# Pacing of the indirect row gathers on the Pool queue in the edge phase

A Trainium2 kernel in raw Bass, reviewed for correctness before it was run.

## The reference

~~~python
import numpy as np
import jax
import jax.numpy as jnp
def _softmax(x, axis=-1):
    return jax.nn.softmax(x, axis=axis)
def _gelu(x):
    return jax.nn.gelu(x, approximate=True)
def _silu(x):
    return jax.nn.silu(x)
def _sigmoid(x):
    return jax.nn.sigmoid(x)
def _layernorm(x, axis=-1, eps=1e-05):
    m = jnp.mean(x, axis=axis, keepdims=True)
    v = jnp.var(x, axis=axis, keepdims=True)
    return (x - m) / jnp.sqrt(v + eps)
def _scatter_add(tgt, idx, src, axis=0):
    return tgt.at[idx].add(src)
def _segment_sum(src, seg, n):
    return jax.ops.segment_sum(src, seg, n)
kernel_name = 'mk_gnn_resnorm_d2_gnn_r8_9f5202'
def setup_inputs(seed: int=0):
    np.random.seed(seed)
    _w = jnp.asarray
    def _rec_inputs():
        import jax
        import jax.numpy as jnp
        _gk = jax.random.key(seed)
        x = -0.0003713 + 1 * jax.random.normal(jax.random.fold_in(_gk, 1), (6250, 128), jnp.float32)
        src = jax.random.randint(jax.random.fold_in(_gk, 2), (200000,), 0, 6250, jnp.int32)
        dst = jnp.minimum((6250 * jax.random.uniform(jax.random.fold_in(_gk, 3), (200000,)) ** 2.0).astype(jnp.int32), 49999)
        _o = jnp.argsort(dst, stable=True)
        src = src[_o]
        dst = dst[_o]
        edge_attr_128 = jax.random.uniform(jax.random.fold_in(_gk, 12), (200000, 128), jnp.float32, 0.0, 1)
        edge_weight = jax.random.uniform(jax.random.fold_in(_gk, 13), (200000,), jnp.float32, 0.0, 4.99999)
        return (x, src, dst, edge_attr_128, edge_weight)
    x, src, dst, edge_attr_128, edge_weight = _rec_inputs()
    def _L0_gnn_setup():
        import jax, jax.numpy as jnp
        import numpy as np
        N_NODES = 12500
        N_RAND_EDGES = 200000
        D = 128
        def _graph_conv(x, W, b, src, dst, norm_src, norm_dst, n_nodes, act):
            h = x @ W
            m = h[src] * norm_src[:, None]
            agg = jax.ops.segment_sum(m, dst, num_segments=n_nodes)
            out = agg * norm_dst[:, None] + b
            return jax.nn.relu(out) if act else out
        key = jax.random.key(seed)
        k_feat, k_src, k_dst, k_w1, k_w2, k_w3 = jax.random.split(key, 6)
        feats = jax.random.normal(k_feat, (N_NODES, D), dtype=jnp.float32)
        src_r = jax.random.randint(k_src, (N_RAND_EDGES,), 0, N_NODES, dtype=jnp.int64)
        dst_r = jax.random.randint(k_dst, (N_RAND_EDGES,), 0, N_NODES, dtype=jnp.int64)
        loops = jnp.arange(N_NODES, dtype=jnp.int64)
        src = jnp.concatenate([src_r, loops])
        dst = jnp.concatenate([dst_r, loops])
        scale = 1.0 / np.sqrt(D)
        W1 = jax.random.normal(k_w1, (D, D), dtype=jnp.float32) * scale
        W2 = jax.random.normal(k_w2, (D, D), dtype=jnp.float32) * scale
        W3 = jax.random.normal(k_w3, (D, D), dtype=jnp.float32) * scale
        b1 = jnp.zeros((D,), dtype=jnp.float32)
        b2 = jnp.zeros((D,), dtype=jnp.float32)
        b3 = jnp.zeros((D,), dtype=jnp.float32)
        return {'feats': feats, 'W1': W1, 'b1': b1, 'W2': W2, 'b2': b2, 'W3': W3, 'b3': b3, 'src': src, 'dst': dst}
    _L0_gnn_all = _L0_gnn_setup()
    _L0_gnn_in = {k: v for k, v in _L0_gnn_all.items() if k in ('W1', 'b1', 'W2', 'b2', 'W3', 'b3')}
    del _L0_gnn_all
    def _L1_gnn_setup():
        import jax, jax.numpy as jnp
        import numpy as np
        IN_FEATS = 128
        OUT_FEATS = 128
        N_NODES = 2500
        N_EDGES = 80000
        R_MIN, R_MAX = (0.0, 5.0)
        LN2 = 0.6931471805599453
        def ssp(x):
            return jax.nn.softplus(x) - LN2
        key = jax.random.key(seed)
        ks = jax.random.split(key, 12)
        h = jax.random.normal(ks[0], (N_NODES, IN_FEATS), dtype=jnp.float32)
        edge_feat = jax.random.uniform(ks[1], (N_EDGES, IN_FEATS), dtype=jnp.float32)
        dist = jax.random.uniform(ks[2], (N_EDGES,), dtype=jnp.float32) * R_MAX
        src = jax.random.randint(ks[3], (N_EDGES,), 0, N_NODES)
        dst = jax.random.randint(ks[4], (N_EDGES,), 0, N_NODES)
        s = 0.1
        W1 = jax.random.normal(ks[5], (IN_FEATS, IN_FEATS), dtype=jnp.float32) * s
        b1 = jnp.zeros((IN_FEATS,), dtype=jnp.float32)
        W2 = jax.random.normal(ks[6], (IN_FEATS, IN_FEATS), dtype=jnp.float32) * s
        b2 = jnp.zeros((IN_FEATS,), dtype=jnp.float32)
        W3 = jax.random.normal(ks[7], (IN_FEATS, OUT_FEATS), dtype=jnp.float32) * s
        b3 = jnp.zeros((OUT_FEATS,), dtype=jnp.float32)
        return {'h': h, 'edge_feat': edge_feat, 'dist': dist, 'src': src, 'dst': dst, 'W1': W1, 'b1': b1, 'W2': W2, 'b2': b2, 'W3': W3, 'b3': b3}
    _L1_gnn_all = _L1_gnn_setup()
    _L1_gnn_in = {k: v for k, v in _L1_gnn_all.items() if k in ('W1', 'b1', 'W2', 'b2', 'W3', 'b3')}
    del _L1_gnn_all
    return {'x': x, 'src': src, 'dst': dst, 'edge_attr_128': edge_attr_128, 'edge_weight': edge_weight, 'L0_gnn_W1': _L0_gnn_in['W1'], 'L0_gnn_b1': _L0_gnn_in['b1'], 'L0_gnn_W2': _L0_gnn_in['W2'], 'L0_gnn_b2': _L0_gnn_in['b2'], 'L0_gnn_W3': _L0_gnn_in['W3'], 'L0_gnn_b3': _L0_gnn_in['b3'], 'L1_gnn_W1': _L1_gnn_in['W1'], 'L1_gnn_b1': _L1_gnn_in['b1'], 'L1_gnn_W2': _L1_gnn_in['W2'], 'L1_gnn_b2': _L1_gnn_in['b2'], 'L1_gnn_W3': _L1_gnn_in['W3'], 'L1_gnn_b3': _L1_gnn_in['b3']}
def reference(x, src, dst, edge_attr_128, edge_weight, L0_gnn_W1, L0_gnn_b1, L0_gnn_W2, L0_gnn_b2, L0_gnn_W3, L0_gnn_b3, L1_gnn_W1, L1_gnn_b1, L1_gnn_W2, L1_gnn_b2, L1_gnn_W3, L1_gnn_b3):
    import jax
    import jax.numpy as jnp
    def _L0_gnn_ref(feats, W1, b1, W2, b2, W3, b3, src, dst):
        import jax, jax.numpy as jnp
        import numpy as np
        N_NODES = 12500
        N_RAND_EDGES = 200000
        D = 128
        def _graph_conv(x, W, b, src, dst, norm_src, norm_dst, n_nodes, act):
            h = x @ W
            m = h[src] * norm_src[:, None]
            agg = jax.ops.segment_sum(m, dst, num_segments=n_nodes)
            out = agg * norm_dst[:, None] + b
            return jax.nn.relu(out) if act else out
        n = feats.shape[0]
        ones = jnp.ones(src.shape[0], dtype=feats.dtype)
        deg_out = jnp.clip(jax.ops.segment_sum(ones, src, num_segments=n), 1.0)
        deg_in = jnp.clip(jax.ops.segment_sum(ones, dst, num_segments=n), 1.0)
        norm_src = jax.lax.rsqrt(deg_out)[src]
        norm_dst = jax.lax.rsqrt(deg_in)
        h = _graph_conv(feats, W1, b1, src, dst, norm_src, norm_dst, n, act=True)
        h = _graph_conv(h, W2, b2, src, dst, norm_src, norm_dst, n, act=True)
        h = _graph_conv(h, W3, b3, src, dst, norm_src, norm_dst, n, act=False)
        return h
    def _L1_gnn_ref(h, edge_feat, dist, src, dst, W1, b1, W2, b2, W3, b3):
        import jax, jax.numpy as jnp
        import numpy as np
        IN_FEATS = 128
        OUT_FEATS = 128
        N_NODES = 2500
        N_EDGES = 80000
        R_MIN, R_MAX = (0.0, 5.0)
        LN2 = 0.6931471805599453
        def ssp(x):
            return jax.nn.softplus(x) - LN2
        n_nodes = h.shape[0]
        centers = jnp.linspace(R_MIN, R_MAX, IN_FEATS, dtype=jnp.float32)
        delta = (R_MAX - R_MIN) / (IN_FEATS - 1)
        coeff = -0.5 / (delta * delta)
        bf = jnp.exp(coeff * (dist[:, None] - centers[None, :]) ** 2)
        bf = ssp(bf @ W1 + b1)
        bf = ssp(bf @ W2 + b2)
        cut = jnp.where(dist < R_MAX, 0.5 * (jnp.cos(jnp.pi * dist / R_MAX) + 1.0), 0.0)
        msg = h[src] * edge_feat * bf * cut[:, None]
        agg = jax.ops.segment_prod(msg, dst, num_segments=n_nodes)
        out = ssp(agg @ W3 + b3)
        return out
    x = _layernorm(x + _L0_gnn_ref(x, L0_gnn_W1, L0_gnn_b1, L0_gnn_W2, L0_gnn_b2, L0_gnn_W3, L0_gnn_b3, src, dst), axis=-1)
    x = _layernorm(x + _L1_gnn_ref(x, edge_attr_128, edge_weight, src, dst, L1_gnn_W1, L1_gnn_b1, L1_gnn_W2, L1_gnn_b2, L1_gnn_W3, L1_gnn_b3), axis=-1)
    return x
_drawn_inputs = setup_inputs
def setup_inputs(seed=0):
    import zlib
    import numpy as np
    out = dict(_drawn_inputs(seed))
    spreads = {'L0_gnn_b1': (0.0, 0.277),
     'L0_gnn_b2': (0.0, 0.1),
     'L0_gnn_b3': (0.0, 0.1),
     'L1_gnn_b1': (0.0, 0.1),
     'L1_gnn_b2': (0.0, 0.1),
     'L1_gnn_b3': (0.0, 0.1)}
    factors = {'edge_weight': 8.0, 'L0_gnn_W1': 7.991}
    for name, (base, spread) in spreads.items():
        noise = np.random.default_rng([zlib.crc32(name.encode()), seed]).standard_normal(out[name].shape)
        drawn = base * np.exp(spread * noise) if base else spread * noise
        out[name] = jnp.asarray(drawn.astype(out[name].dtype))
    for name, factor in factors.items():
        out[name] = (out[name] * factor).astype(out[name].dtype)
    return out
~~~

## The kernel before

This version passed the check below.

Parts that the change does not touch are left out, as marked.

~~~python
import math
import numpy as np
import concourse.bass as bass
from concourse import mybir
from contextlib import ExitStack
F32 = mybir.dt.float32
BF16 = mybir.dt.bfloat16
F32R = mybir.dt.float32r
I32 = mybir.dt.int32
ALU = mybir.AluOpType
ACT = mybir.ActivationFunctionType
P = 128
N = 6250
E = 200000
D = 128
NT = -(-N // P)
NP = NT * P
CH = -(-E // P)
C4 = 4
BLK = P * C4
STREAMS = 8
SUPER = 4
PBLK = STREAMS * P
TS = SUPER * -(-E // (P * STREAMS * SUPER))
EPP = STREAMS * TS
EP = P * EPP
CT = -(-(EP // P) // P)
GS = 10
IS = 7 * GS
IH = NT * IS
SB = 490
BLOCKS = 16
S = BLOCKS * SB
ITS = S // IS
ST = -(-S // P)
SP_ = ST * P
PARTS = 2
NG7 = 7
RING = 7
WIDE = 2
NEAR = 4
NEARC = NEAR * IS
PADNODE = 8191
SRCBITS = 13
CUTOFF = 5.0
LN2 = 0.6931471805599453
SOFT_MAX = 18.0
EPS = 1e-5
DELTA = CUTOFF / (D - 1)
COEFF = -0.5 / (DELTA * DELTA)
KT = 2 * STREAMS
KW = TS // 2
KL = E - (P - 1) * EPP
SUPERS = TS // SUPER
HGRP = 4
groups = [(a, min(a + HGRP, NT)) for a in range(0, NT, HGRP)]
NG = len(groups)
assert 0 < KL < EPP and KL % SUPER == 0 and KT % 4 == 0 and TS % 2 == 0 and KW <= P
assert CH + N - 1 <= S and BLOCKS * SB == ITS * IS and NT == NG7 * NG7
def gnn(nc, x, src, dst, edge_attr, edge_weight, w1, b1, w2, b2, w3, b3, v1, c1, v2, c2, v3, c3, out):
    scratch = lambda name, shape, dt: nc.dram_tensor(name, shape, dt, kind="Internal").ap()
# ... lines 62 to 69 left out
    ONES_ROW = EP
# ... lines 71 to 73 left out
    with outer:
        sb_in = lambda stack: (lambda name, shape, dt=F32: stack.enter_context(nc.sbuf_tensor(name, shape, dt)))
        sb = sb_in(outer)
        sem = lambda name: outer.enter_context(nc.semaphore(name))
        prep_sems = []
        def psem(name):
            prep_sems.append(nc.alloc_semaphore(name=name))
# ... lines 81 to 99 left out
        psum = outer.enter_context(nc.psum_tensor("psum", [P, 8 * 512], F32))
        banks = [psum[:, 512 * i:512 * i + 512] for i in range(8)]
        x_sb = sb("x_sb", [P, NT, D])
        with ExitStack() as ph:
# ... lines 104 to 126 left out
            RTILES = 9
# ... lines 128 to 159 left out
            RB = [-(-j * 16 * IS // P) for j in range(8)]
# ... lines 161 to 164 left out
            FIRSTS = CT * (2 * P + NT + ST) + 1
# ... lines 166 to 177 left out
            first_hots = []
            for n, at in ((P, 0), (NT, P), (P, P + NT), (ST, 2 * P + NT)):
                first_hots.append(flat[:, CT * at:CT * (at + n)].rearrange("p (c n) -> p c n", n=n))
            TBANKS = 3
            fills = []
# ... lines 183 to 204 left out
            with nc.Block() as block:
# ... lines 206 to 264 left out
                @block.gpsimd
                def _(pool):
                    nc.gpsimd.memset(ones_row[:], 1.0)
                    nc.gpsimd.iota(iota_i, [[1, P]], base=0, channel_multiplier=0)
# ... lines 269 to 272 left out
                    pk_rows = pk_d.rearrange("(c e) -> c e", e=P)
                    pool.wait_ge(s_chunk, 1)
                    pool.wait_ge(s_pks, 16)
                    for j in range(7):
                        if j >= 2:
                            pool.wait_ge(s_hib, j - 1)
                        for t in range(RB[j], RB[j + 1]):
                            pool.indirect_dma_start(out=rows[:, j % 2, t - RB[j], :], out_offset=None, in_=pk_rows,
                                                    in_offset=bass.IndirectOffsetOnAxis(ap=chunk_i[:, t:t + 1], axis=0)
                                                    ).then_inc(s_row[j], 16)
                @block.vector
                def _(dve):
# ... lines 285 to 371 left out
                    def hots(i, u):
                        r, at = u % 2, bass.ds(i * (4 * IS) + u * IS, IS)
                        lo_of = lo_t[:, at].rearrange("p (g s) -> p g s", g=7)
                        nc.vector.tensor_tensor(lo_hot[:, r], lo_of.unsqueeze(2).to_broadcast([P, 7, P, GS]),
                                                rep_lo[:].unsqueeze(1).to_broadcast([P, 7, P, GS]), ALU.is_equal)
                        pairs_of = (NT + 1) // 2
                        nc.vector.tensor_tensor(hi_hot[:, r].rearrange("p s (h a) -> p s h a", a=2),
                                                hi_t[:, at, :].unsqueeze(2).to_broadcast([P, IS, pairs_of, 2]),
                                                rep_hi[:].rearrange("p (h a) -> p h a", a=2).unsqueeze(1).to_broadcast(
                                                    [P, IS, pairs_of, 2]), ALU.is_equal).then_inc(s_hots, 1)
# ... lines 382 to 582 left out
        with ExitStack() as ph:
# ... lines 584 to 622 left out
            LATE = next(t for t in range(NT) if blocks_for(t) == BLOCKS)
            assert NT - 7 < LATE < NT
            PARTS_AT = {7: 0, 8: 1, 10: 2, 12: 3, 14: 4}
            assert all(blocks_for(7 * q + 6) <= b - 1 for b, q in PARTS_AT.items())
            X_AT = {5: 0, 6: 1, 7: 2, 8: 3, 10: 4, 12: 5, 14: 6}
            LEAD = [(0, g) for g in range(5)] + [(1, g) for g in range(5)] + [(0, 5), (0, 6), (1, 5), (1, 6)]
            FIRST_DONE = LEAD.index((0, 6)) + 1
# ... lines 630 to 649 left out
            NORMS = [(7 * q, 7 * q + 7) for q in range(6)] + [(42, LATE), (LATE, NT)]
            CUTS = (0, 35, LATE, NT)
            NORMS_TO = (5, 7, 8)
            STORES = [(7 * q, 7 * q + 7) for q in range(5)] + [(35, LATE), (LATE, NT)]
# ... lines 654 to 658 left out
            with nc.Block() as block:
# ... lines 660 to 707 left out
                @block.gpsimd
                def _(pool):
                    for t in range(NT):
                        pool.indirect_dma_start(out=pairs[:, t, :], out_offset=None, in_=pair_d,
                                                in_offset=bass.IndirectOffsetOnAxis(ap=last_i[:, t:t + 1], axis=0)
                                                ).then_inc(s_pairs, 16)
                    for k in range(1, 4):
                        pool.wait_ge(s_hp, NG7 * k)
                        for t in range(NT):
                            stored = blocks_for(t)
                            if t == 0 or stored != blocks_for(t - 1):
                                for r in range(2):
                                    mine = (BLOCKS * (k - 1) + stored + 1 - r) // 2
                                    pool.wait_ge(s_hst[r], 32 * (mine + 1))
                            pool.indirect_dma_start(out=x_sb[:, t, :], out_offset=None, in_=h_d[0:stored * SB, :],
                                                    in_offset=bass.IndirectOffsetOnAxis(ap=last_i[:, t:t + 1], axis=0)
                                                    ).then_inc(s_xg[t // NG7] if t < LATE else s_xl, 16)
# ... lines 725 to 898 left out
                        nc.vector.tensor_tensor(hps[:, 7 * q:7 * q + 7, 1, :], x_sb[:, 7 * q:7 * q + 7, :],
                                                hps_f[:, 7 * q:7 * q + 7, 0, :], ALU.subtract).then_inc(s_hp, 1)
                    def last_rows():
                        dve.wait_ge(s_pairs, 16 * NT)
                        link(nc.vector.tensor_scalar(has_f[:], pairs[:, :, 1], 0.0, None, ALU.is_gt))
                        nc.vector.tensor_scalar(alt_f[:], has_f[:], float(-ONES_ROW), float(ONES_ROW), ALU.mult, ALU.add)
                        link(nc.vector.scalar_tensor_tensor(has_f[:], pairs[:, :, 0], -1.0, has_f[:], ALU.add, ALU.mult))
                        nc.vector.tensor_tensor(last_row[:], has_f[:], alt_f[:], ALU.add)
                    nc.vector.memset(halves[:], 0.5)
                    nc.vector.memset(soft_max[:], SOFT_MAX)
                    nc.vector.tensor_scalar(center[:], pcol[:], -DELTA, None, ALU.mult).then_inc(s_cst, 1)
                    dve.sem_inc(s_scan, 2)
                    def first_bias():
                        dve.wait_ge(s_v, 16 * 4)
                        nc.vector.tensor_scalar(c1_less[:], c1_sb[:], -LN2, None, ALU.add)
                        link(nc.vector.tensor_scalar(c1_turned[:], c1_sb[:], -1.0, SOFT_MAX, ALU.mult, ALU.add))
                    def layer_norm(i):
                        a, b = NORMS[i]
                        q = a // 7
                        dve.wait_ge(s_xr[q % 2], 16 * (q // 2 + 1 + q // 6))
                        gathered(dve, q, 3, b == NT)
                        nc.vector.tensor_tensor(x_sb[:, a:b, :], x_sb[:, a:b, :], x_again[:, q % 2, a - 7 * q:b - 7 * q],
                                                ALU.add).then_inc(s_ln, 1)
                        dve.wait_ge(s_ln, i + 1)
                        if i:
                            dve.wait_ge(s_bn, 2 * i)
                        for t in range(a, b):
                            last = nc.vector.bn_stats(stat[:, t - a, :], x_sb[:, t, :])
                        last.then_inc(s_bn, 1)
                        dve.wait_ge(s_bn, 2 * i + 1)
                        for t in range(a, b):
                            last = nc.vector.bn_aggr(mom[:, t, :], stat[:, t - a, :])
                        last.then_inc(s_bn, 1)
                    def reciprocals(i):
                        a, b = CUTS[i], CUTS[i + 1]
                        dve.wait_ge(s_bn, 2 * NORMS_TO[i])
                        link(nc.vector.tensor_scalar(rstd[:, a:b], mom[:, a:b, 1], EPS, None, ALU.add))
                        nc.vector.reciprocal(rstd[:, a:b], rstd[:, a:b]).then_inc(s_rv, 1)
                    def normalise(i):
                        a, b = STORES[i]
                        dve.wait_ge(s_sd, 1 + (a >= 35) + (a >= LATE))
                        for t in range(a, b):
                            last = nc.vector.tensor_scalar(x_sb[:, t, :], x_sb[:, t, :], mom[:, t, 0:1], rstd[:, t:t + 1],
                                                           ALU.subtract, ALU.mult)
                        last.then_inc(s_x1, 1)
                    scale_h(0, 0)
                    scale_h(0, 1)
                    rest_h(0, 0)
                    widen(0)
                    widen(1)
                    for n in range(3 * BLOCKS):
                        k, b = divmod(n, BLOCKS)
                        if n == 0:
                            clear_carry(0)
                            for q in range(1, NG7):
                                if q + 1 < NG7:
                                    scale_h(0, q + 1)
                                rest_h(0, q)
                                widen(q + 1)
                            first_bias()
                        for g in range(NG7):
                            lead = NG7 * b + g if k and b < 2 else -1
                            if lead in (2, 10):
                                rest_h(k, 5 if b == 0 else 6)
                            if n:
                                widen(NG7 * n + g + 1)
                            if lead == FIRST_DONE:
                                post(At(n - 1), FIRST_DONE)
                            elif g == 0 and n and not (k and b == 1):
                                post(At(n - 1))
                                if b == 0:
                                    clear_carry(k)
                            if n == 1 and g == 1:
                                dve.wait_ge(s_w, 16 * 6)
                            if lead == FIRST_DONE + 1:
                                bias_rows(k, At(n - 1))
                            elif n and g == 1 and not (k and b == 1):
                                bias_rows((n - 1) // BLOCKS, At(n - 1))
                            if lead in (1, 9):
                                scale_h(k, 5 if b == 0 else 6)
                            elif k < 2 and b in PARTS_AT and g == 2:
                                scale_h(k + 1, PARTS_AT[b])
                            elif k < 2 and b == BLOCKS - 1 and 1 <= g <= 5:
                                rest_h(k + 1, g - 1)
                            elif k == 2 and b in PARTS_AT and g == 2:
                                layer_norm(PARTS_AT[b])
                            if n == 4 and g == 3:
                                last_rows()
                            if n == 2 * BLOCKS + 14 and g == 4:
                                dve.wait_ge(s_ln, 5)
                                nc.vector.memset(x_again[:, 0, 6, :], 0.0).then_inc(s_xz, 1)
                            if n == 3 * BLOCKS - 2:
                                if g == 3:
                                    reciprocals(0)
                                elif g >= 5:
                                    normalise(g - 5)
                            if n == 3 * BLOCKS - 1:
                                if 2 <= g <= 4:
                                    normalise(g)
                                elif g == 5:
                                    layer_norm(5)
                    post(At(3 * BLOCKS - 1))
                    bias_rows(2, At(3 * BLOCKS - 1))
                    layer_norm(6)
                    reciprocals(1)
                    normalise(5)
                    layer_norm(7)
                    reciprocals(2)
                    normalise(6)
        with ExitStack() as ph:
            sbt = sb_in(ph)
            U = 4
            Q = 4
            R = 2
            V = 2
            hgat = sbt("hgat", [P, U, STREAMS, D])
            one_b = sbt("one_b", [96, P], BF16)
            c2_b = sbt("c2_b", [96, BLK], BF16)
            c2_hi, c2_mid, c2_lo = (sbt(n, [96, BLK], BF16) for n in ("c2_hi", "c2_mid", "c2_lo"))
            c2_rest = sbt("c2_rest", [96, BLK])
            rows_e = sbt("rows_e", [P, 2, STREAMS, SUPER, D])
            ef = sbt("ef", [P, 2, STREAMS, SUPER, D])
            going = sbt("going", [P, STREAMS, D])
            dist = sbt("dist4", [P, Q, PBLK])
            a1 = sbt("a14", [P, R, PBLK])
            a2 = sbt("a24", [P, V, PBLK])
            by_stream = lambda tile: tile.rearrange("p (s d) -> p s d", d=D)
            fa, fb, fixed = by_stream(a1[:, 0]), by_stream(a2[:, 0]), hgat[:, 0]
            fa_t, fb_t = dist[:, 0], dist[:, 1]
            ct = dist[:, 2:4].rearrange("p q n -> p (q n)")[:, 0:PBLK + 1]
            ps1 = [psum[:, PBLK * r:PBLK * (1 + r)] for r in range(2)]
            ps2 = [psum[:, PBLK * (2 + r):PBLK * (3 + r)] for r in range(2)]
            s_v, s_keep, s_reset, s_run = (sem(n) for n in (
                "s_edge_products", "s_kept_part", "s_reset_part", "s_step_run"))
            s_sq4, s_bas4, s_z14, s_r1, s_e14, s_l14, s_b14 = (sem(n) for n in (
                "s_squared4", "s_basis4", "s_z14", "s_r1", "s_e14", "s_l14", "s_first_softplus"))
            s_z24, s_one, s_r2, s_e24, s_l24, s_g4, s_fin = (sem(n) for n in (
                "s_z24", "s_bias_ready", "s_r2", "s_e24", "s_l24", "s_g4_ready", "s_filter_in_place"))
            s_clear, s_link4 = sem("s_pads_cleared"), sem("s_link4")
            s_di = [sem(f"s_dist4_in{r}") for r in range(Q)]
            s_ei = [sem(f"s_ef4_in{r}") for r in range(2)]
            s_gt = [sem(f"s_hgat{r}") for r in range(U)]
            s_rst = [sem(f"s_run_stored{r}") for r in range(2)]
            s_fab, s_ft, s_ftc, s_ct, s_ctt, s_fg, s_fx, s_fs = (sem(n) for n in (
                "s_factors_ready", "s_factors_turned", "s_factors_copied", "s_carries", "s_carries_turned",
                "s_fix_rows_in", "s_fix_rows_ready", "s_fix_rows_stored"))
            wt_row = wt_d.rearrange("(a b) -> a b", a=1)
            run_rows = run_d[0:EP, :].rearrange("(p s t) d -> p s (t d)", s=STREAMS, t=TS)
            stored_in = lambda r: 16 * len(range(r, SUPERS, 2))
            LASTS = [min(KL - s * TS, TS) // SUPER for s in range(-(-KL // TS))]
            with nc.Block() as block:
                @block.sync
                def _(sp):
                    def store_run(j):
                        sp.wait_ge(s_run, SUPER * (j + 1))
                        sp.dma_start(run_rows[:, :, SUPER * j * D:SUPER * (j + 1) * D],
                                     rows_e[:, j % 2].rearrange("p s t d -> p s (t d)")).then_inc(s_rst[j % 2], 16)
                    def load_dist(f):
                        if f < TS:
                            if f >= Q:
                                sp.wait_ge(s_z14, f - Q + 1)
                            sp.dma_start(dist[:, f % Q], wt_row[:, f * PBLK:(f + 1) * PBLK].to_broadcast([P, PBLK])
                                         ).then_inc(s_di[f % Q], 16)
                    def load_ef(j):
                        if j < SUPERS:
                            if j >= 2:
                                sp.wait_ge(s_fin, SUPER * (j - 1))
                            into = ef[:, j % 2].rearrange("p s t d -> p s (t d)")
                            at = slice(SUPER * j * D, SUPER * (j + 1) * D)
                            for p0, p1 in ((0, 112), (112, P - 1)):
                                sp.dma_start(into[p0:p1], ef_most[p0:p1, :, at]).then_inc(s_ei[j % 2], 16)
                            n = sum(1 for m in LASTS if j < m)
                            of_last = bass.AP(edge_attr.tensor, ((P - 1) * EPP + SUPER * j) * D,
                                              [[EPP * D, 1], [TS * D, n], [1, SUPER * D]])
                            sp.dma_start(into[P - 1:P, 0:n], of_last).then_inc(s_ei[j % 2], 16)
                    for r in range(Q):
                        load_dist(r)
                    sp.wait_ge(s_clear, 1)
                    for j in range(2):
                        load_ef(j)
                    for f in range(TS + 2):
                        load_dist(f + Q)
                        j = f // SUPER - 1
                        if f % SUPER == 2 and 0 <= j < SUPERS - 1:
                            load_ef(j + 2)
                            store_run(j)
                    store_run(SUPERS - 1)
                    for r in range(2):
                        sp.wait_ge(s_rst[r], stored_in(r))
                @block.gpsimd
                def _(pool):
                    for f in range(TS):
                        if f >= U:
                            pool.wait_ge(s_v, f - U + 1)
                        for s in range(STREAMS):
                            pool.indirect_dma_start(out=hgat[:, f % U, s, :], out_offset=None, in_=x1_d,
                                                    in_offset=bass.IndirectOffsetOnAxis(ap=edge_src[:, s, f:f + 1], axis=0)
                                                    ).then_inc(s_gt[f % U], 16)
                    pool.wait_ge(s_v, TS)
                    for r in range(2):
                        pool.wait_ge(s_rst[r], stored_in(r))
                    for s in range(STREAMS):
                        pool.indirect_dma_start(out=fixed[:, s, :], out_offset=None, in_=run_d,
                                                in_offset=bass.IndirectOffsetOnAxis(ap=e_row[:, s:s + 1], axis=0)
                                                ).then_inc(s_fg, 16)
                    pool.wait_ge(s_fx, 1)
                    for s in range(STREAMS):
                        pool.indirect_dma_start(out=run_d, out_offset=bass.IndirectOffsetOnAxis(ap=e_row[:, s:s + 1], axis=0),
                                                in_=fixed[:, s, :], in_offset=None).then_inc(s_fs, 16)
                    pool.wait_ge(s_fs, 16 * STREAMS)
                @block.scalar
                def _(act):
                    def square(f):
                        if f < TS:
                            act.wait_ge(s_di[f % Q], 16 * (f // Q + 1))
                            nc.scalar.activation(dist[:, f % Q], dist[:, f % Q], ACT.Square, bias=center[:]
                                                 ).then_inc(s_sq4, 1)
                    def gauss(f):
                        if f < TS:
                            act.wait_ge(s_sq4, f + 1)
                            nc.scalar.activation(dist[:, f % Q], dist[:, f % Q], ACT.Exp, scale=COEFF).then_inc(s_bas4, 1)
                    def rest1(f):
                        if f < TS:
                            act.wait_ge(s_z14, f + 1)
                            if f >= R:
                                act.wait_ge(s_z24, f - R + 1)
                            nc.scalar.activation(a1[:, f % R], ps1[f % 2], ACT.Relu, bias=c1_turned[:], scale=-1.0
                                                 ).then_inc(s_r1, 1)
                    def exp1(f):
                        if f < TS:
                            act.wait_ge(s_r1, f + 1)
                            nc.scalar.activation(a1[:, f % R], a1[:, f % R], ACT.Exp, bias=soft_max[:], scale=-1.0
                                                 ).then_inc(s_e14, 1)
                    def log1(f):
                        if f < TS:
                            act.wait_ge(s_e14, f + 1)
                            nc.scalar.activation(a1[:, f % R], a1[:, f % R], ACT.Ln, bias=halves[:], scale=0.5
                                                 ).then_inc(s_l14, 1)
                    def rest2(f):
                        if f >= 0:
                            act.wait_ge(s_z24, f + 1)
                            if f >= V:
                                act.wait_ge(s_g4, f - V + 1)
                            nc.scalar.activation(a2[:, f % V], ps2[f % 2], ACT.Relu, bias=soft_max[:], scale=-1.0
                                                 ).then_inc(s_r2, 1)
                    def exp2(f):
                        if f >= 0:
                            act.wait_ge(s_r2, f + 1)
                            nc.scalar.activation(a2[:, f % V], a2[:, f % V], ACT.Exp, bias=soft_max[:], scale=-1.0
                                                 ).then_inc(s_e24, 1)
                    def log2(f):
                        if f >= 0:
                            act.wait_ge(s_e24, f + 1)
                            nc.scalar.activation(a2[:, f % V], a2[:, f % V], ACT.Ln, bias=halves[:], scale=0.5
                                                 ).then_inc(s_l24, 1)
                    nc.scalar.preload_act_table_set("natural_log_exp_and_others")
                    for f in range(2):
                        square(f)
                        gauss(f)
                    for n in range(TS + 1):
                        rest1(n)
                        square(n + 2)
                        exp1(n)
                        rest2(n - 1)
                        log1(n)
                        exp2(n - 1)
                        gauss(n + 2)
                        log2(n - 1)
                @block.tensor
                def _(pe):
                    def z1(f):
                        pe.wait_ge(s_bas4, f.value(1, 1))
                        if f.reg is not None or f.const >= 2:
                            pe.wait_ge(s_b14, f.value(1, -1))
                        for a in range(0, PBLK, BLK):
                            last = nc.tensor.matmul(ps1[f.parity()][:, a:a + BLK], v1_sb[:], dist[:, f.ring(Q), a:a + BLK],
                                                    start=True, stop=True)
                        last.then_inc(s_z14, 1)
                    def z2(f):
                        z = ps2[f.parity()]
                        if f.reg is not None or f.const >= 2:
                            pe.wait_ge(s_run, f.value(1, -1))
                        for a in range(0, PBLK, BLK):
                            nc.tensor.matmul(z[:, a:a + BLK], one_b[:], c2_b[:], start=True, stop=False)
                            if a == 0:
                                pe.wait_ge(s_b14, f.value(1, 1))
                            for c in range(C4):
                                at = a + c * P
                                last = nc.tensor.matmul(z[:, at:at + D], a1[:, f.parity(), at:at + P], v2_sb[:],
                                                        start=False, stop=c == C4 - 1)
                        last.then_inc(s_z24, 1)
                    TURNS = (TS - 1 - Q) // Q
                    z1(At(0))
                    pe.wait_ge(s_one, 1)
                    for n in range(Q):
                        z1(At(n + 1))
                        z2(At(n))
                    with pe.Fori(0, TURNS) as it:
                        for h in range(Q):
                            z1(At(Q + h + 1, it, Q))
                            z2(At(Q + h, it, Q))
                    for n in range(Q * (TURNS + 1), TS):
                        if n + 1 < TS:
                            z1(At(n + 1))
                        z2(At(n))
                    pe.wait_ge(s_fab, 2)
                    for f_, of in ((fa, ps1[0]), (fb, ps1[1])):
                        for s in range(STREAMS):
                            last = nc.tensor.transpose(of[:, s * P:(s + 1) * P], f_[:, s, :], ident[:])
                    last.then_inc(s_ft, 1)
                    pe.wait_ge(s_ct, 2)
                    carry_of = ct[:, 0:PBLK].rearrange("d (p s) -> d s p", s=STREAMS)
                    for s in range(STREAMS):
                        last = nc.tensor.transpose(ps2[0][:, s * D:(s + 1) * D], carry_of[:, s, :], ident[:])
                    last.then_inc(s_ctt, 1)
                @block.vector
                def _(dve):
                    links = [0]
                    def link(ins):
                        links[0] += 1
                        ins.then_inc(s_link4, 1)
                        dve.wait_ge(s_link4, links[0])
                    rows_of = lambda f: rows_e[:, f // SUPER % 2, :, f % SUPER, :]
                    all_of = lambda tile, f: tile[:, :, f:f + 1].to_broadcast([P, STREAMS, D])
                    def first_softplus(f):
                        dve.wait_ge(s_l14, f + 1)
                        nc.vector.scalar_tensor_tensor(a1[:, f % R], ps1[f % 2], c1_less[:, 0:1], a1[:, f % R], ALU.add,
                                                       ALU.max).then_inc(s_b14, 1)
                    def larger(f):
                        z = ps2[f % 2]
                        dve.wait_ge(s_l24, f + 1)
                        nc.vector.scalar_tensor_tensor(z, z, -LN2, a2[:, f % V], ALU.add, ALU.max).then_inc(s_g4, 1)
                    def times_ef(f):
                        z, j = by_stream(ps2[f % 2]), f // SUPER
                        dve.wait_ge(s_g4, f + 1)
                        dve.wait_ge(s_ei[j % 2], 48 * (j // 2 + 1))
                        nc.vector.tensor_tensor(z, z, ef[:, j % 2, :, f % SUPER, :], ALU.mult).then_inc(s_fin, 1)
                    def products(f):
                        z = by_stream(ps2[f % 2])
                        dve.wait_ge(s_fin, f + 1)
                        dve.wait_ge(s_gt[f % U], 16 * STREAMS * (f // U + 1))
                        nc.vector.tensor_tensor(z, hgat[:, f % U], z, ALU.mult).then_inc(s_v, 1)
                    def keep(f):
                        if f:
                            dve.wait_ge(s_run, f)
                        nc.vector.tensor_tensor(going[:], rows_of(f - 1 if f else 2 * SUPER - 1), all_of(edge_same, f),
                                                ALU.mult).then_inc(s_keep, 1)
                    def reset(f):
                        dve.wait_ge(s_keep, f + 1)
                        nc.vector.tensor_tensor(going[:], going[:], all_of(edge_first, f), ALU.add).then_inc(s_reset, 1)
                    def run_on(f):
                        j = f // SUPER
                        dve.wait_ge(s_v, f + 1)
                        dve.wait_ge(s_reset, f + 1)
                        if j >= 2 and f % SUPER == 0:
                            dve.wait_ge(s_rst[j % 2], 16 * (j // 2))
                        nc.vector.tensor_tensor(rows_of(f), going[:], by_stream(ps2[f % 2]), ALU.mult).then_inc(s_run, 1)
                    nc.vector.memset(ef[96:P].rearrange("p r s t d -> p (r s t d)"), 1.0).then_inc(s_clear, 1)
                    nc.vector.memset(one_b[:], 1.0)
                    nc.vector.memset(c2_b[:], 0.0)
                    nc.vector.memset(rows_of(2 * SUPER - 1), 0.0)
                    link(nc.vector.tensor_copy(c2_hi[:], c2_all[0:96, :]))
                    link(nc.vector.tensor_tensor(c2_rest[:], c2_all[0:96, :], c2_hi[:], ALU.subtract))
                    link(nc.vector.tensor_copy(c2_mid[:], c2_rest[:]))
                    link(nc.vector.tensor_tensor(c2_rest[:], c2_rest[:], c2_mid[:], ALU.subtract))
                    link(nc.vector.tensor_copy(c2_lo[:], c2_rest[:]))
                    for p, part in ((0, c2_hi), (32, c2_mid), (64, c2_lo)):
                        last = nc.vector.tensor_copy(c2_b[p:p + 1, :], part[p:p + 1, :])
                    last.then_inc(s_one, 1)
                    first_softplus(0)
                    keep(0)
                    for f in range(TS):
                        if f + 1 < TS:
                            first_softplus(f + 1)
                        reset(f)
                        larger(f)
                        times_ef(f)
                        products(f)
                        run_on(f)
                        if f + 1 < TS:
                            keep(f + 1)
                    last = rows_of(TS - 1)
                    of_part = lambda tile: tile[:].unsqueeze(2).to_broadcast([P, STREAMS, D])
                    dve.wait_ge(s_run, TS)
                    nc.vector.tensor_tensor(fa, last, of_part(part_same), ALU.mult).then_inc(s_fab, 1)
                    link(nc.vector.tensor_tensor(fb, last, of_part(part_new), ALU.mult))
                    nc.vector.tensor_tensor(fb, fb, of_part(part_one), ALU.add).then_inc(s_fab, 1)
                    nc.vector.memset(ct[:, 0:1], 1.0).then_inc(s_ct, 1)
                    dve.wait_ge(s_ft, 1)
                    in_order = lambda tile: tile.rearrange("d (p s) -> d s p", s=STREAMS)
                    nc.vector.tensor_copy(in_order(fa_t), ps1[0].rearrange("d (s p) -> d s p", p=P))
# ... lines 1290 to 1295 left out
        with ExitStack() as ph:
# ... lines 1297 to 1304 left out
            ZB = 4
# ... lines 1306 to 1315 left out
            with nc.Block() as block:
# ... lines 1317 to 1329 left out
                @block.gpsimd
                def _(pool):
                    for g, (a, b) in enumerate(groups):
                        for t in range(a, b):
                            pool.indirect_dma_start(out=prod[:, t, :], out_offset=None, in_=run_d,
                                                    in_offset=bass.IndirectOffsetOnAxis(ap=last_row[:, t:t + 1], axis=0)
                                                    ).then_inc(s_pg[g], 16)
# ... lines 1337 to 1432 left out
_INS = ["x", "src", "dst", "edge_attr_128", "edge_weight",
        "L0_gnn_W1", "L0_gnn_b1", "L0_gnn_W2", "L0_gnn_b2", "L0_gnn_W3", "L0_gnn_b3",
        "L1_gnn_W1", "L1_gnn_b1", "L1_gnn_W2", "L1_gnn_b2", "L1_gnn_W3", "L1_gnn_b3"]
def kernel(**inputs):
# ... lines 1437 to 1440 left out
    for name in _INS:
        a = np.ascontiguousarray(inputs[name])
        arrays[f"in_{name}"] = a
        args.append(nc.dram_tensor(f"in_{name}", a.shape, mybir.dt.from_np(a.dtype), kind="ExternalInput").ap())
    res = nc.dram_tensor("out_x", (N, D), F32, kind="ExternalOutput").ap()
# ... lines 1446 to 1449 left out
~~~

## The change

The edge phase fetches eight rows-per-partition gathers for each step into the four-slot ring `hgat`, all issued from the Pool queue. The change paces that queue: before each gather it waits for the gather issued two places earlier, so at most two are outstanding at once. The target count is worked out from the gather's running number, using the per-slot semaphores `s_gt` that the vector engine already waits on.

~~~diff
--- before.py
+++ after.py
@@ -1090,8 +1090,11 @@
                     for f in range(TS):
                         if f >= U:
                             pool.wait_ge(s_v, f - U + 1)
                         for s in range(STREAMS):
+                            at = STREAMS * f + s - 2
+                            if at >= 0:
+                                pool.wait_ge(s_gt[at // STREAMS % U], 16 * (at // STREAMS // U * STREAMS + at % STREAMS + 1))
                             pool.indirect_dma_start(out=hgat[:, f % U, s, :], out_offset=None, in_=x1_d,
                                                     in_offset=bass.IndirectOffsetOnAxis(ap=edge_src[:, s, f:f + 1], axis=0)
                                                     ).then_inc(s_gt[f % U], 16)
                     pool.wait_ge(s_v, TS)
~~~

## The check

The check is the build for the chip, then a run in the instruction-level simulator with its race detector on. The run must end, and the outputs must be finite and agree with the reference within bounds. The ways it can end:

A. it passes
B. a data race: two accesses to the same memory (SBUF, PSUM or DRAM) that nothing orders, a PSUM bank conflict among them
C. a semaphore race: a wait that different increments can meet, or an increment or clear that is not ordered with a wait and can change what the wait sees
D. deadlock or hang: instructions wait on each other for ever, whether the build finds the cycle, the simulator stops, or the run times out
E. NaN or inf turns up in an output or on the way
F. wrong values: finite, but they differ from the reference by more than the check allows
G. a read of memory that was never written or still holds another tile's data, or an access out of bounds
H. the build refuses the kernel: no space, an operand or instruction that the hardware rules do not allow, or a check of the builder such as low-precision accumulation
I. the chip stops the program with an error

## The review, before the run

**What changed.** Gather number n = 8f + s now waits for number `at` = n − 2, at `16 * (at // STREAMS // U * STREAMS + at % STREAMS + 1)` on `s_gt[at // STREAMS % U]`. No buffer, operand or consumer changes.

**Count arithmetic.** Slot r receives 8 × 16 = 128 per step, for f = r, r + 4, and so on. For at = 0 the target is 16 on `s_gt[0]`, for at = 7 it is 128, for at = 8 it is 16 on `s_gt[1]`, and for at = 32 it is 144 on `s_gt[0]`. Each target equals the total of that slot's increments up to and including gather `at`. TS is 196, so the largest target is 16·8·49 = 6272, which `products` already waits for.

**Deadlock.** Every gather waited for stands earlier in the same Pool program. Its completion depends on no later Pool instruction, so the new waits always end. `pool.wait_ge(s_v, f - U + 1)` is unchanged, and the vector engine reaches that value from gathers already issued. Safe.

**Buffer reuse of `hgat`.** Slot f % 4 is rewritten only after `s_v` ≥ f − 3, which `products(f - 4)` signals. The reader still waits for `16 * STREAMS * (f // U + 1)`, the full count of all eight gathers. Step f + 4 cannot add to the slot before `products(f)` is done, so that wait is exact. No data race and no stale read.

**End of the phase.** `fixed` is `hgat[:, 0]`. It is refilled after `pool.wait_ge(s_v, TS)`, as before. Safe.

**Shapes, indices, numerics.** The gather's operands are untouched. Values should be the same if the run ends. The extra Pool waits are ordinary instructions, and the slowdown should not reach a timeout.

**The place that deserves least trust: what meets the new wait.** Before n = 2, gathers 0 and 1 are both in flight and both end in `.then_inc(s_gt[0], 16)`. The wait is `s_gt[0]` ≥ 16. Gather 0 can supply that count, but so can gather 1, or a mixture of partial increments from both. Nothing orders the increments of one against those of the other across the 16 engines.

The next wait, before n = 3, is `s_gt[0]` ≥ 32 with gathers 0, 1 and 2 issued. Any two of the three meet it. Being past the previous wait does not prove that gather 0 is the one that landed.

For at % 8 from 0 to 6, gather at + 1 adds to the same semaphore and is already issued, so all of these waits are ambiguous. Only at % 8 = 7 is exact: its target is the slot's full total, and the next gather uses another semaphore. Seven waits in eight therefore have competing increments, starting with the third gather of the phase.

The Trainium skill's page "DMA: Bandwidth & Descriptors" warns about this pattern. A DMA's 16 counts come from engines that finish independently. A wait for 16·(k+1) can pass before DMA k has landed when DMA k+1 shares its semaphore, and the page's remedy is one semaphore per in-flight slot.

The rest of the shown kernel keeps to that discipline. `s_di` has four semaphores with one load outstanding on each. `s_ei` is waited on only at 48, for its three loads together. `s_rst` alternates between two semaphores, and `run_on` waits for the earlier store before it produces what the later one sends.

No data depends on the paced wait, so the ambiguity would not change the output. A race detector that checks semaphores would still report it. The pass case needs the detector to treat completions on the Pool queue as first-in, first-out, and no line of the kernel establishes that order.

**A sound version.** Wait only on full slot totals, or give the pacing alternate semaphores by gather parity with the consumer's waits adjusted. With the alternate semaphores, each then has one gather outstanding.

Chances: A 15%, B 3%, C 76%, D 2%, E 0.5%, F 1%, G 0.5%, H 1.5%, I 0.5%.

Forecast: C

## The result

The version failed with a semaphore race.

~~~text
SemaphoreRace: Pool (I-16854) waits for semaphore $172 s_hgat0 >= 16, which can be met by Pool (I-16848) (incremented it to 16) and also by Pool (I-16851) (incremented it to 32): on hardware the wait may pass after either.
~~~

## The repair

A later version passed the same check. Against the failing version:

~~~diff
--- before.py
+++ after.py
@@ -1084,22 +1084,20 @@
                             store_run(j)
                     store_run(SUPERS - 1)
                     for r in range(2):
                         sp.wait_ge(s_rst[r], stored_in(r))
                 @block.gpsimd
                 def _(pool):
                     for f in range(TS):
                         if f >= U:
                             pool.wait_ge(s_v, f - U + 1)
+                            pool.wait_ge(s_z24, f - 2)
                         for s in range(STREAMS):
-                            at = STREAMS * f + s - 2
-                            if at >= 0:
-                                pool.wait_ge(s_gt[at // STREAMS % U], 16 * (at // STREAMS // U * STREAMS + at % STREAMS + 1))
                             pool.indirect_dma_start(out=hgat[:, f % U, s, :], out_offset=None, in_=x1_d,
                                                     in_offset=bass.IndirectOffsetOnAxis(ap=edge_src[:, s, f:f + 1], axis=0)
                                                     ).then_inc(s_gt[f % U], 16)
                     pool.wait_ge(s_v, TS)
                     for r in range(2):
                         pool.wait_ge(s_rst[r], stored_in(r))
                     for s in range(STREAMS):
                         pool.indirect_dma_start(out=fixed[:, s, :], out_offset=None, in_=run_d,
                                                 in_offset=bass.IndirectOffsetOnAxis(ap=e_row[:, s:s + 1], axis=0)
~~~

## Why

**The fault.** The added wait stands in front of every gather from the third on:

`pool.wait_ge(s_gt[at // STREAMS % U], 16 * (at // STREAMS // U * STREAMS + at % STREAMS + 1))`

It is meant to say "gather number `at` has landed". All eight gathers of one step end in the same `.then_inc(s_gt[f % U], 16)`, and the gather after `at` is already issued when the wait runs. The count says how many increments have arrived. It does not say whose they were.

**The message.** `s_gt` is built by `sem(f"s_hgat{r}")`, so `s_hgat0` is `s_gt[0]`. The formula gives 16 on `s_gt[0]` only for `at` = 0, which is f = 0, s = 2, the third gather.

Just before it, in Pool order, stand gathers 0 and 1, with no wait between them, because `at` is −2 and −1 there. They are the only earlier increments of this semaphore, so they are I-16848 and I-16851. In the simulated order the first raised the count to 16 and the second to 32. For the detector nothing orders the two gathers' increments of this semaphore, so either could bring the count to 16. The detector reports that wait.

**How far it reaches.** By the same count every wait with `at % 8` from 0 to 6 has a competitor, namely gather `at` + 1 on the same semaphore. Only `at % 8` = 7 asks for the slot's whole total while the next gather uses another semaphore. Of the 1566 waits (196 × 8 − 2), 195 are exact and 1371 are not. The message names only the first.

**What was sound.** `products` waits for `16 * STREAMS * (f // U + 1)`, the total of all eight gathers. The next step on that slot is held back by `pool.wait_ge(s_v, f - U + 1)`. No second writer can help to meet the consumer's wait.

**The repair.** Deleting `at`, its test and the `s_gt` wait removes the race. The version before the change has none of these lines and passed. This is a cure, since the ambiguous wait no longer exists, but it gives up the limit of two outstanding gathers.

The added `pool.wait_ge(s_z24, f - 2)` has nothing to do with removing the race. It is another kind of pacing: step f's gathers start only after `z2(f - 3)`. `s_z24` gets one increment per step from the last matmul of `z2`, on one engine that completes its matmuls in order, so exactly one increment meets each target.

It closes no cycle. `z2(f - 3)` waits for runs and softplus results that need gathers of step f − 5 at the latest. This reading takes `f.value(1, -1)` as f − 1; the class `At` is among the lines left out. The new wait does not act in the first four steps, so those 32 gathers go out unpaced.

**Not settled.** No timing is shown for any version, so neither pacing is shown to help. A version that keeps two in flight with alternating semaphores by gather parity, and adjusts the consumer's waits, should also be sound; not run.

## On a chip

On a chip the wait could pass while gather `at` has only partly landed, as the Trainium skill's page "DMA: Bandwidth & Descriptors" states for two DMAs in flight on one semaphore. From the code, the harm would be looser pacing and not wrong data, because `products` waits for the full count before it reads `hgat`. Whether more than two outstanding gathers would matter on the chip is not shown.

## The review in hindsight

The review named the cause and chose the right letter. The step that decided it was to stop at correct totals no longer: after finding that "Each target equals the total of that slot's increments up to and including gather `at`", it asked which increments could meet the target. Listing the gathers in flight before n = 2 gave "Gather 0 can supply that count, but so can gather 1", which is the pair that the tool reports.

It also kept the consumer's wait apart from the pacing wait, and so did not mistake the ambiguity for a data race on `hgat`. The 15% left for a pass rested on the possibility that the detector treats Pool completions as first-in, first-out; the run shows that it does not. No flaw that bears on the forecast appears in the argument; the waits on `s_ei` are at multiples of 48, not only at 48.

## What to carry to other kernels

When a wait is added on a semaphore that already exists, list every increment that may be in flight at that point. A correct running total is not enough if a later DMA on the same semaphore is already issued with no wait for the counted ones before it, even from the same queue. If the wait is for the total of everything issued on the semaphore, check that nothing further can be issued on it before this wait, or a wait of the issuer for the same count, is met. If each DMA in flight has its own semaphore, check that it is not used again before its wait, or a wait of the issuer for the same count, is met. A wait used only for pacing is checked like any other, even if no data depends on it.
